# A change to a kernel

A Trainium2 kernel in raw Bass. Each change is traced through the code before it is run; then its result is given, and at the end why.

## The inputs

The reference program's inputs, by name, type and shape:

~~~text
x: float32 [32, 96, 48, 48]
L0_conv_in_proj_w: float32 [96, 96]
L0_conv_in_proj_b: float32 [96]
L0_conv_skip_w: float32 [1, 1, 5]
L0_conv_skip_b: float32 [1]
L0_conv_conv2d_w: float32 [96, 1, 3, 3]
L0_conv_conv2d_b: float32 [96]
L0_conv_local_w: float32 [96, 1, 3, 3]
L0_conv_local_b: float32 [96]
L0_conv_bn_gamma: float32 [96]
L0_conv_bn_beta: float32 [96]
L0_conv_x_proj_w: float32 [2, 38, 96]
L0_conv_dt_projs_w: float32 [2, 96, 6]
L0_conv_dt_projs_b: float32 [2, 96]
L0_conv_A_logs: float32 [192, 16]
L0_conv_Ds: float32 [192]
L0_conv_norm_gamma: float32 [96]
L0_conv_norm_beta: float32 [96]
L0_conv_out_proj_w: float32 [96, 96]
L0_conv_out_proj_b: float32 [96]
L0_ffn_W1: float32 [384, 96]
L0_ffn_b1: float32 [384]
L0_ffn_W2: float32 [96, 384]
L0_ffn_b2: float32 [96]
L1_conv_weight: float32 [96, 96, 3, 3]
L1_conv_bias: float32 [96]
L1_conv_offset_w: float32 [18, 96, 3, 3]
L1_conv_offset_b: float32 [18]
L1_conv_mask_w: float32 [9, 96, 3, 3]
L1_conv_mask_b: float32 [9]
L1_ffn_W1: float32 [384, 96]
L1_ffn_b1: float32 [384]
L1_ffn_W2: float32 [96, 384]
L1_ffn_b2: float32 [96]
~~~

## The kernel

This version passes the check below. Parts that the changes do not touch are left out, as marked.

~~~python
import numpy as np
import concourse.bass as bass
from concourse import mybir
from contextlib import ExitStack
F32 = mybir.dt.float32
BF16 = mybir.dt.bfloat16
F16 = mybir.dt.float16
FP8 = mybir.dt.float8e5
I32 = mybir.dt.int32
ALU = mybir.AluOpType
ACT = mybir.ActivationFunctionType
AX = mybir.AxisListType
IMAGES, C, H, W = 32, 96, 48, 48
L = H * W
PH, PW = H + 2, W + 2
CH = 8 * W
NCH = L // CH
P = 128
NT = L // P
K, N, DTR = 2, 16, 6
SC = 2 * CH
NSC = L // SC
HID = 4 * C
NHID = HID // P
TAPS = 9
CENTRE = (H // 2) * W + W // 2
MAGIC = 1.5 * 2.0 ** 23
LOG_MAX = 78.28
# ... lines 29 to 34 stand in the diff
    c = {}
    c["ident"] = np.eye(P, dtype=np.float32)
    c["centring"] = (np.eye(C) - 1.0 / C).astype(np.float32)
    c["mean"] = np.full((C, C), 1.0 / C, np.float32)
    c["ones"] = np.ones((P, P), np.float32)
    j, i = np.meshgrid(np.arange(P), np.arange(P), indexing="ij")
    c["before"] = (j < i).astype(np.float32)
# ... lines 42 to 52 left out
    c["border"] = np.ones((1, PH, PW), np.float32)
    c["border"][:, 0] = c["border"][:, -1] = 0
# ... lines 55 to 60 stand in the diff
    return ap.rearrange("p (u v) -> p u v", v=CH)
def build_program(nc, I, out, B=IMAGES):
    with ExitStack() as top:
        def sbt(ctx, name, shape, dt=F32):
            return ctx.enter_context(nc.sbuf_tensor(name, shape, dt))
        def sems(ctx, *names):
            got = {n: ctx.enter_context(nc.semaphore(n)) for n in names}
            return got
        ps = top.enter_context(nc.psum_tensor("ps", [P, 8, 512], F32))
        sorted_dram = nc.dram_tensor("sorted_rows", [L, C], F32, kind="Internal").ap()
        yrows_dram = nc.dram_tensor("scan_rows", [L, C], F32, kind="Internal").ap()
        local_dram = nc.dram_tensor("local_all", [B, C, L], F32, kind="Internal").ap()
        c_dram = nc.dram_tensor("c_rows", [2, N, SC], F32, kind="Internal").ap()
        mamba_dram = nc.dram_tensor("mamba_all", [B, C, L], F32, kind="Internal").ap()
# ... lines 75 to 89 stand in the diff
        b2h = [sb(f"b2h{i}", [C, 1], FP8) for i in range(2)]
        zsum = sb("zsum", [C, B])
        gate = sb("gate", [C, B])
        stats = sb("stats", [C, B * NCH, 6])
        bn_scale = sb("bn_scale", [C, 1])
# ... lines 95 to 106 stand in the diff
        COL = {n: i for i, n in enumerate(
            ["conv_b", "local_b", "bn_g", "bn_b", "dt_b0", "dt_b1", "ds0", "ds1", "n_g", "n_b", "out_b", "skip_b",
             "def_b", "ds"])}
        col = {n: cols[:, i:i + 1] for n, i in COL.items()}
        skip_w = cols[:, 20:25]
        conv_w = cols[:, 30:39]
        local_w = cols[:, 40:49]
# ... lines 114 to 138 left out
        with ExitStack() as ctx:
            aug = sbt(ctx, "aug", [C, C + 1])
            scaled = sbt(ctx, "scaled", [C, TAPS, C + 1])
            shifts = sbt(ctx, "shifts", [C, 5, C])
            pickf = sbt(ctx, "pickf", [C, NG, P])
# ... lines 144 to 161 stand in the diff
                def _(sp):
                    for dst, name in loads:
                        sp.dma_start(flat(dst), I[name]).then_inc(S["w_loaded"], 16)
                    for j, g, k in spread:
                        src = I["a_log"][g * GS:(g + 1) * GS, k * N + j:(k + 1) * N:NG]
                        sp.dma_start(a_log[j * GS:(j + 1) * GS, k, :, g], src, allow_slow_non_contiguous=True).then_inc(S["w_loaded"], 16)
                @block.tensor
                def _(pe):
                    pe.wait_ge(S["w_loaded"], 16 * (len(loads) + len(spread)))
                    pe.wait_ge(S["w_scaled"], 1)
                    for t in range(TAPS):
                        m = pe.transpose(ps[0:C + 1, t // 4, (t % 4) * C:(t % 4 + 1) * C], scaled[:, t, :], ident[0:C, 0:C])
                    m.then_inc(S["w_turned"], 1)
                    for k in range(K):
                        m = pe.matmul(ps[0:C, 4 + k, 0:C], xp_dt[:, k, :], dt_w[:, k, :], start=True, stop=True)
                    m.then_inc(S["w_dtprod"], 1)
                @block.scalar
                def _(act):
                    act.wait_ge(S["w_loaded"], 16 * (len(loads) + len(spread)))
                    act.wait_ge(S["w_cap"], 1)
# ... lines 182 to 187 stand in the diff
                    act.activation(pick[:], pickf[:], ACT.Copy)
# ... lines 189 to 201 stand in the diff
                    dve.wait_ge(S["w_loaded"], 16 * (len(loads) + len(spread)))
                    dve.tensor_scalar(a_log[:], a_log[:], LOG_MAX, None, ALU.min).then_inc(S["w_cap"], 1)
                    for t in range(TAPS):
# ... lines 205 to 211 stand in the diff
                                                 in1=band[:], op0=ALU.mult, op1=ALU.add).then_inc(S["w_band"], 1)
                    dve.tensor_tensor(col["ds"], col["ds0"], col["ds1"], ALU.add)
                    dve.tensor_scalar(col["n_g"], col["n_g"], -0.5 / C, None, ALU.mult)
                    for i in range(2):
                        dve.tensor_copy(b1h[i][:], b1f[i][:], saturate=False)
                        dve.tensor_copy(b2h[i][:], b2f[i][:], saturate=False).then_inc(S["w_dve"], 1)
                    dve.wait_ge(S["w_dve"], 2)
# ... lines 219 to 222 left out
        with ExitStack() as loop:
            M = pass_one_memory(sbt, loop)
            S = sems(loop, "n_x", "n_ctr", "n_sq", "n_var", "n_inv", "n_xn", "n_conv", "n_silu", "n_pad", "a_step", "v_step",
# ... lines 226 to 230 left out
                     *[f"s_dtr{g}" for g in range(CG)], *[f"s_dxr{g}" for g in range(CG)],
                     *[f"s_crep{i}" for i in range(CRING)],
                     "s_breps", "s_decay", "s_carried", "s_drive", "s_scanned", "s_weighted",
                     "s_added", "s_y", "s_yturned", "s_yrows", "s_ystored",
# ... lines 235 to 241 stand in the diff
                        mamba=mamba_dram, c=c_dram)
            with ExitStack() as ctx:
                F = sems(top, "f_border")
                with nc.Block() as block:
                    @block.sync
                    def _(sp):
                        sp.dma_start(M["xn"][C:C + 1].rearrange("p a b -> p (a b)"), I["border"]).then_inc(F["f_border"], 16)
# ... lines 249 to 266 left out
            if B - 3 >= LAPS:
                with nc.Fori(0, (B - 3) // LAPS, hint_back_edge=True) as group:
                    image = LAPS * group + alone
# ... lines 270 to 273 left out
        with ExitStack() as ctx:
# ... lines 275 to 278 left out
            S = sems(top, "m_mv", "m_dev", "m_inv", "m_scale", "m_prod", "m_z", "m_zs", "m_max", "m_diff", "m_exp",
                     "m_sum", "m_mean")
            tmp = sbt(ctx, "tmp_bn", [C, 2])
            with nc.Block() as block:
                @block.vector
                def _(dve):
                    dve.bn_aggr(mv[:], stats[:].rearrange("p a b -> p (a b)")).then_inc(S["m_mv"], 1)
                    dve.tensor_scalar(zsum[:], zsum[:], 1.0 / L, None, ALU.mult).then_inc(S["m_mean"], 1)
# ... lines 287 to 289 left out
                    dve.tensor_tensor(bn_scale[:], tmp[:, 0:1], col["bn_g"], ALU.mult).then_inc(S["m_scale"], 1)
                    dve.wait_ge(S["m_scale"], 1)
                    dve.tensor_tensor(tmp[:, 1:2], mv[:, 0:1], bn_scale[:], ALU.mult).then_inc(S["m_prod"], 1)
# ... lines 293 to 303 left out
                def _(act):
                    act.wait_ge(S["m_mv"], 1)
                    act.activation(tmp[:, 0:1], mv[:, 1:2], ACT.Sqrt, bias=eps5[0:C]).then_inc(S["m_dev"], 1)
# ... lines 307 to 313 left out
                    pe.matmul(ps[0:C, 0, 0:B], band[:], zsum[:], start=True, stop=True).then_inc(S["m_z"], 1)
            nc.all_engine_barrier()
# ... lines 316 to 322 stand in the diff
            names = ("p_local", "p_mamba", "p_x", "p_silu", "p_gate", "p_mix", "p_proj", "p_x1", "p_ctr1", "p_sq1", "p_var1", "p_rs1",
                     "p_xq1", "p_hid", "p_rnd", "p_bias", "p_quant", "p_lin1", "p_yr1", "p_yb1", "p_x2",
# ... lines 325 to 329 left out
            S = sems(loop, *names)
            got = [S[f"p_got{i}"] for i in range(GRING)]
            own = [s for s in S.values() if s not in got]
            with ExitStack() as ctx:
                Z = sems(top, "z_set", "z_done")
                zero_rows = sbt(ctx, "zero_rows", [PH, CORNERS * C])
                with nc.Block() as block:
                    @block.vector
# ... lines 338 to 343 stand in the diff
                    @block.sync
                    def _(sp):
                        sp.wait_ge(Z["z_set"], 3)
                        for table in tables:
                            for r in range(PH):
# ... lines 349 to 355 stand in the diff
                                     allow_slow_non_contiguous=True).then_inc(Z["z_done"], 16)
# ... lines 357 to 363 stand in the diff
            pass_two(nc, ps, S, M, weights, dram, B + 3, lambda r: 0 <= r - 2 < B,
                     lambda r: r - 2)
            clear(own, got)
Q = K * NSC
NG, CG = 4, 3
GS = C // CG
ROUND = NG * CG
STEPS = Q * ROUND
HC = 4
# ... lines 373 to 396 left out
def pass_one_memory(sbt, ctx):
    b = lambda name, shape, dt=F32: sbt(ctx, name, shape, dt)
# ... lines 399 to 405 stand in the diff
        rank_o=b("rank_o", [P, NT], I32), rank_s=b("rank_s", [P, NT], I32), rank_e=b("rank_e", [P, NT], I32),
        xs=b("xs", [C, L]), y=b("y", [C, L]),
        mag=b("mag", [C, SC]), one_e=b("one_e", [C, SC]), rel=b("rel", [C, SC]), rest=b("rest", [C, SC]),
        bq=b("bq", [C, 2, SC], BF16), cq=b("cq", [2 * N, SC]),
        dtr=b("dtr", [P, 2, CG, SC]), dxr=b("dxr", [P, 2, CG, SC]), crep=b("crep", [P, CRING, SC]),
        decay=b("decay", [P, 3, SC]), h=b("h", [P, HR, SC]), hc=b("hc", [P, HC, SC]), carry=b("carry", [P, 2, ROUND]))
def pass_one(nc, ps, S, M, Wt, dram, e_image, s_image, o_image, n_image, laps):
# ... lines 413 to 415 left out
    BY, BS, BV = 0, 6, 7
    col, ident = Wt["col"], Wt["ident"]
    x, xn, xpad, sim, rows, unit = (M[n] for n in ("x", "xn", "xpad", "sim", "rows", "unit"))
    inv, newton, squares = (M["work"][:, i, :] for i in range(3))
    eout = (M["eout"][:], M["work"][:, 0:2, :].rearrange("p a b -> p (a b)"))
# ... lines 421 to 425 left out
    dtr, dxr, crep, decay, h, hc = (M[n] for n in ("dtr", "dxr", "crep", "decay", "h", "hc"))
    chunk = lambda c: slice(c * CH, (c + 1) * CH)
    third = lambda c: slice(c * SC, (c + 1) * SC)
    flat = ps[:].rearrange("p b c -> p (b c)")
    def wide(first, parts, n=SC):
        return flat[0:parts, first * 512:first * 512 + n]
    pieces = [(0, 512), (512, SC)]
    def direction(q):
        q = q % Q
        return q // NSC, (q % NSC if q < NSC else NSC - 1 - q % NSC)
# ... lines 436 to 457 left out
    each.update(o_rows=NCH + 1, n_x=16, s_rows=16, s_ystored=16 * len(backs), s_y=Q, s_dtx=R, s_relu=R, s_r1=R,
                o_stored=16 * NCH, o_scatter=16 * NT, e_gather=16 * NT, e_saved0=32, e_saved1=16)
    def past(name):
        return lap[0] * each[name]
    def before(q):
# ... lines 463 to 476 left out
    def bank_of(kind, i):
        return 2 + 2 * (use[lap[0], kind, i] % 2)
    def wait_free(pe, kind, i):
# ... lines 480 to 482 left out
        i, kind, n = order_of_use[at - 2]
        name = {"dt": "s_relu", "bc": "s_r1", "step": "s_scanned", "back": "s_yrows", "eback": "e_out",
                "seq": "s_xs"}[kind]
        pe.wait_ge(S[name], each[name] * i + (rounds.index(n) if kind in ("dt", "bc") else n) + 1)
# ... lines 487 to 494 left out
    with nc.Block() as block:
        @block.sync
        def _(sp):
            def spread(q, src, rep, done):
                for g in range(CG):
                    for j in range(NG):
                        sp.dma_start(rep[j * GS:(j + 1) * GS, q % 2, g, :],
                                     src[g * GS:(g + 1) * GS, :]).then_inc(S[f"{done}{g}"], 16)
            def spread_steps(q):
                sp.wait_ge(S["s_sum"], before(q) + 1)
# ... lines 505 to 507 left out
                sp.wait_ge(S["s_dtx"], before(q) + 1)
                spread(q, mag, dxr, "s_dxr")
            def spread_c(g):
# ... lines 511 to 513 left out
                if g >= CRING:
                    sp.wait_ge(S["s_weighted"], CG * (g - CRING + 1))
# ... lines 516 to 519 left out
            def store_c(q):
                sp.wait_ge(S["s_cq"], before(q) + 1)
# ... lines 522 to 568 left out
        def _(pe):
            def steps_of(q):
                wait_free(pe, "dt", q)
                if q == Q:
                    pe.wait_ge(S["s_xs"], past("s_xs") + 1)
# ... lines 574 to 586 stand in the diff
                if not E or i:
                    pe.wait_ge(S["s_y"], past("s_y") + i - E + NSC + 1)
# ... lines 589 to 612 left out
            def replicate(s):
                q, ng, cg = cut(s)
# ... lines 615 to 617 left out
                for a, b in pieces:
                    m = pe.matmul(wide(bank_of("step", s), P)[:, a:b], Wt["pick"][:, ng, :], bq[:, q % 2, a:b],
                                  start=True, stop=True)
                m.then_inc(S["s_breps"], 1)
            def add_state(v):
                q, ng, cg = cut(v)
                pe.wait_ge(S["s_weighted"], v + 1)
# ... lines 625 to 631 stand in the diff
                c, part = sub_chunk(s, NORM, 3)
                if c is not None and part == 0:
                    if c == 0:
                        pe.wait_ge(S["n_x"], past("n_x") + 16)
                        if E:
                            pe.wait_ge(S["e_saved1"], past("e_saved1") + 16)
                        if O:
# ... lines 639 to 649 stand in the diff
                        pe.wait_ge(S["n_xn"], past("n_xn") + min(c + 2, NCH))
                        if c >= 1:
                            pe.wait_ge(S["n_silu"], past("n_silu") + c)
# ... lines 653 to 659 stand in the diff
                        m.then_inc(S["n_conv"], 1)
            def order(s):
# ... lines 662 to 697 left out
            def local_conv(s):
                c, part = sub_chunk(s, LOCAL, LPARTS)
                if c is not None and part < LPARTS - 1:
                    if part == 0 and c >= 1:
                        pe.wait_ge(S["o_local"], past("o_local") + c)
                    elif part == 0 and lap[0]:
# ... lines 704 to 710 stand in the diff
                        m.then_inc(S["o_lconv"], 1)
# ... lines 712 to 735 left out
        def _(act):
            act.preload_act_table_set("natural_log_exp_and_others")
            steps = [0]
            def magnitude(q):
# ... lines 740 to 745 left out
                act.activation(mag[:], wide(bank_of("dt", q), C), ACT.Abs, bias=bias).then_inc(S["s_abs"], 1)
# ... lines 747 to 749 left out
                act.activation(rel[:], wide(bank_of("dt", q), C), ACT.Relu, bias=bias).then_inc(S["s_relu"], 1)
# ... lines 751 to 755 left out
                act.activation(one_e[:], mag[:], ACT.Identity, bias=Wt["ones"][0:C, 0:1]).then_inc(S["s_one"], 1)
            def logarithm(q):
                act.wait_ge(S["s_err"], before(q) + 1)
                act.activation(one_e[:], one_e[:], ACT.Ln).then_inc(S["s_log"], 1)
            def inputs(q):
# ... lines 761 to 766 left out
                act.activation(bq[:, q % 2, :], wide(bank_of("bc", q), C), ACT.Copy).then_inc(S["s_hi"], 1)
                act.activation(cq[:], wide(bank_of("bc", q), 2 * N), ACT.Copy).then_inc(S["s_cq"], 1)
            def middle(q):
                act.wait_ge(S["s_r1"], before(q) + 1)
                act.activation(bq[32:64, q % 2, :], rest[32:64, :], ACT.Copy)
                act.activation(bq[64:96, q % 2, :], rest[64:96, :], ACT.Copy).then_inc(S["s_mid"], 1)
            def lower(q):
                act.wait_ge(S["s_r2"], before(q) + 1)
                act.activation(bq[64:96, q % 2, :], rest[64:96, :], ACT.Copy).then_inc(S["s_lo"], 1)
            def rows_of(i):
# ... lines 777 to 783 left out
                act.activation(srows[:, TPS * c + 5, :], at[:, 512:512 + C], ACT.Copy).then_inc(S["s_yrows"], 1)
            def sequence(i):
# ... lines 786 to 789 left out
                act.activation(xs[:, third(i)], wide(bank_of("seq", i), C), ACT.Copy).then_inc(S["s_xs"], 1)
            def decays(s):
                q, ng, cg = cut(s)
                if ng == 0 and (q >= 1 or lap[0]):
                    act.wait_ge(S[f"s_dtr{cg}"], 16 * NG * (R * lap[0] + q))
                if past("s_scanned") + s >= 3:
                    act.wait_ge(S["s_scanned"], past("s_scanned") + s - 2)
                act.activation(decay[:, s % 3, :], dtr[:, q % 2, cg, :], ACT.Exp,
                               scale=Wt["a_neg"][:, direction(q)[0], ng, cg:cg + 1]).then_inc(S["s_decay"], 1)
# ... lines 799 to 925 left out
        def _(dve):
# ... lines 927 to 936 left out
                dve.tensor_tensor(rest[:], wide(bank_of("bc", q), C), bq[:, q % 2, :],
                                  ALU.subtract).then_inc(S["s_r1"], 1)
            def drives(s):
                q, ng, cg = cut(s)
# ... lines 941 to 945 left out
            def recurrence(v):
                q, ng, cg = cut(v)
# ... lines 948 to 954 left out
                first = 0.0
                if q % NSC:
                    dve.wait_ge(S["s_carried"], kept_until(v - ROUND))
                    first = carry[:, (q - 1) % 2, v % ROUND:v % ROUND + 1]
# ... lines 959 to 967 left out
                    dve.scalar_tensor_tensor(out=y[:, part], in0=xs[:, part], scalar=col["ds"],
                                             in1=wide(BY, C), op0=ALU.mult, op1=ALU.add).then_inc(S["s_y"], 1)
# ... lines 970 to 1081 left out
        def _(pool):
# ... lines 1083 to 1090 left out
            def step_inputs(q):
                pool.wait_ge(S["s_sum"], before(q) + 1)
                pool.tensor_tensor(mag[:], rel[:], xs[:, span(q)], ALU.mult).then_inc(S["s_dtx"], 1)
            def remainder_low(q):
                pool.wait_ge(S["s_mid"], before(q) + 1)
# ... lines 1096 to 1107 left out
            def ties(s):
                t, _ = sub_chunk(s, O_CMP, 1, NT)
                if t is not None:
# ... lines 1111 to 1119 left out
                    pool.tensor_scalar(M["same"][:], sim[:, t * P:(t + 1) * P], M["dist"][:, t:t + 1], None,
                                       ALU.is_equal).then_inc(S["o_same"], 1)
                    pool.wait_ge(S["o_same"], past("o_same") + t + 1)
                    pool.tensor_tensor(M["tie"][:, t % 2, :], M["same"][:], Wt["before"][:],
                                       ALU.mult).then_inc(S["o_tie"], 1)
            def pad(s):
                c, part = sub_chunk(s, CONV + 3, 3)
                if c is not None and part == 0:
# ... lines 1128 to 1130 left out
                    pool.tensor_copy(xpad[:, 1 + 8 * c:9 + 8 * c, 1:1 + W],
                                     x[:, chunk(c)].rearrange("p (r x) -> p r x", x=W)).then_inc(S["n_pad"], 1)
# ... lines 1133 to 1144 left out
            for i, s, v in steps_of_lap():
                if O:
                    ties(s)
                if Sc:
# ... lines 1149 to 1152 left out
                    if v >= HC:
                        pool.wait_ge(S["s_added"], v - HC + 1)
                    pool.tensor_tensor(hc[:, v % HC, :], h[:, v % HR, :], crep[:, g % CRING, :],
                                       ALU.mult).then_inc(S["s_weighted"], 1)
# ... lines 1157 to 1178 left out
NPT = L // PT
ROWT = CH // PT
SPLIT = 4
WTILES = 12
def pass_two_memory(sbt, ctx):
# ... lines 1184 to 1190 stand in the diff
        h16=b("h16", [P, 2, NHID, CH], F16), r16=b("r16", [P, 2, NHID, CH], F16), hq=b("hq", [P, 2, NHID, CH], FP8),
        y16=b("y16", [C, 2, CH], F16), z16=b("z16", [C, 2, CH], F16),
# ... lines 1193 to 1196 left out
        G=b("G", [P, GRING, TAPS, CORNERS * C]), cols=b("cols_t", [C, 2, TAPS, CH]), x3=b("x3", [C, L]))
def pass_two(nc, ps, S, M, Wt, dram, stages, has, image):
# ... lines 1199 to 1201 left out
    BM, BN, BV, BH, BT, BW = 0, 1, 2, 3, 5, 7
    col, ident = Wt["col"], Wt["ident"]
    part = lambda c: slice(c * CH, (c + 1) * CH)
    h16, r16, hq, y16, z16 = M["h16"], M["r16"], M["hq"], M["y16"], M["z16"]
# ... lines 1206 to 1215 left out
    def of_e(w):
        r, c = divmod(w - 2, NCH)
        return (r, c) if has(r) else None
# ... lines 1219 to 1246 left out
    def slot(g):
        return g % GRING
# ... lines 1249 to 1254 left out
    KIND = {"c": 0, "e": 1}
# ... lines 1256 to 1259 left out
    def positions(dve, first, last, idx, wts, splits):
# ... lines 1261 to 1279 left out
        dve.tensor_scalar(idx[:, r], up[:, 0], float(PW + 1), None, ALU.add).then_inc(S["p_idx"], 1)
# ... lines 1281 to 1287 left out
    with nc.Block() as block:
        @block.sync
        def _(sp):
            outs = stored = 0
            for w in range(PERIODS):
                c, d, f, n = of_c(w), of_d(w), of_f(w), next_one(w)
                if w % NCH == LASTP - 1 and n is not None:
                    if c is not None:
                        sp.wait_ge(S["p_mix"], nth(of_c, w) + 1)
                    sp.dma_start(M["local"][:], dram["local"][image(n)]).then_inc(S["p_local"], 16)
                    if c is not None:
                        sp.wait_ge(S["p_proj"], nth(of_c, w) + 1)
                    sp.dma_start(M["mix"][:], dram["mamba"][image(n)]).then_inc(S["p_mamba"], 16)
# ... lines 1301 to 1312 left out
                if f is not None:
# ... lines 1314 to 1316 left out
                    sp.dma_start(dram["out"][image(f[0])][:, part(f[1])], M["x3"][:, part(f[1])]).then_inc(S["p_out"], 16)
                    outs += 1
                if w % NCH == LASTP - 1 and n is not None:
                    if c is not None:
                        sp.wait_ge(S["p_x2"], nth(of_c, w) + 1)
                    sp.dma_start(M["x_t"][:], dram["x"][image(n)]).then_inc(S["p_x"], 16)
# ... lines 1323 to 1327 left out
        def _(pool):
            for g in issued:
# ... lines 1330 to 1337 left out
                for k in range(TAPS):
                    pool.indirect_dma_start(M["G"][:, slot(g), k, :], None, table(r),
                                            bass.IndirectOffsetOnAxis(M["idx"][side(r)][:, t, k:k + 1], 0)
                                            ).then_inc(S[f"p_got{slot(g)}"], 16)
# ... lines 1342 to 1346 left out
        def _(pe):
            def turn_samples(t, part):
                n = 3 * turned_before(t) + part
                if t >= 1:
                    pe.wait_ge(S["p_prod"], 2 * nth(of_tile, t - 1) + min(part, 1) + 1)
# ... lines 1352 to 1358 stand in the diff
                pe.wait_ge(S["p_cols"], 3 * (turned_before(TILES * w) + 1))
                if nth(of_e, w):
                    pe.wait_ge(S["p_xq3"], nth(of_e, w))
                if of_d(w) is not None:
                    pe.wait_ge(S["p_row"], nth(of_d, w) + 1)
# ... lines 1364 to 1381 stand in the diff
                    pe.wait_ge(S[ready], n + 1)
                for j in range(half * NHID // 2, (half + 1) * NHID // 2):
                    u = NHID * i + j
# ... lines 1385 to 1388 left out
            def second(kind, w, w2, done):
# ... lines 1390 to 1396 stand in the diff
                c, d, e, f = of_c(w), of_d(w), of_e(w), of_f(w)
                q = of_q(w) if 6 <= u < 11 else None
                nc_, nd, ne, nf, nq = nth(of_c, w), nth(of_d, w), nth(of_e, w), nth(of_f, w), nth(of_q, w)
# ... lines 1400 to 1404 left out
                if u == 0 and f is not None:
# ... lines 1406 to 1409 left out
                    second("e", w - 1, Wt["w2q"][1], "p_lin3")
                if u == 1 and c is not None:
                    pe.wait_ge(S["p_mix"], nc_ + 1)
                    if w % NCH == LASTP:
# ... lines 1414 to 1420 stand in the diff
                    if ne:
# ... lines 1422 to 1424 left out
                    for r in range(ROWT):
                        m = pe.transpose(ps[0:PT, BN, r * C:(r + 1) * C], M["xflat"][:, r * PT:(r + 1) * PT],
# ... lines 1427 to 1482 left out
        def _(act):
            act.preload_act_table_set("natural_log_exp_and_others")
            def columns(t, third):
# ... lines 1486 to 1489 left out
                if v % TILES == 0 and third == 0 and in_stages(of_e, w):
                    act.wait_ge(S["p_conv"], nth(of_e, w) + 1)
                k = min(4, TAPS - 4 * third)
                act.activation(M["cols"][:, e % 2, 4 * third:4 * third + k, (v % TILES) * P:(v % TILES + 1) * P],
                               ps[0:C, BT + n % 2, 0:k * P].rearrange("p (a b) -> p a b", b=P),
                               ACT.Copy).then_inc(S["p_cols"], 1)
            def square(n, c, bank, sq):
                act.wait_ge(S["p_ctr" + n], c + 1)
                act.activation(sq[:], ps[0:C, bank, 0:CH], ACT.Square).then_inc(S["p_sq" + n], 1)
            def inverse(n, c, rs, eps):
                act.wait_ge(S["p_var" + n], c + 1)
                act.activation(rs[:], ps[0:C, BV, 0:CH], ACT.Ln, bias=eps[0:C]).then_inc(S["p_step"], 1)
# ... lines 1502 to 1504 left out
            def rounded(kind, w, half):
                i = turn[kind, w]
                for j in range(half * NHID // 2, (half + 1) * NHID // 2):
                    act.wait_ge(S["p_hid"], NHID * i + j + 1)
                    act.activation(h16[:, KIND[kind], j, :], ps[:, BH + (NHID * i + j) % 2, 0:CH],
                                   ACT.Copy).then_inc(S["p_rnd"], 1)
            def quantized(kind, w):
                act.wait_ge(S["p_bias"], turn[kind, w] + 1)
# ... lines 1513 to 1516 left out
            for w, u in places:
# ... lines 1518 to 1559 left out
                if u == 8 and c is not None:
                    act.wait_ge(S["p_lin1"], nc_ + 1)
                    act.activation(y16[:, 0, :], ps[0:C, BV, 0:CH], ACT.Copy).then_inc(S["p_yr1"], 1)
# ... lines 1563 to 1570 left out
                if w % NCH == LASTP - 1 and u == 11 and next_one(w) is not None:
                    act.wait_ge(S["p_local"], 16 * (next_before(w) + 1))
                    act.activation(M["local"][:], M["local"][:], ACT.Silu, bias=Wt["bn_shift"][:],
                                   scale=Wt["bn_scale"][:]).then_inc(S["p_silu"], 1)
                    act.preload_act_table_set("natural_log_exp_and_others")
        @block.vector
        def _(dve):
# ... lines 1578 to 1584 left out
            def multiply(g, half):
                r, t = of_tile(g)
                at = 2 * nth(of_tile, g) + half
                if half == 0 and g >= AHEAD:
                    dve.wait_ge(S[f"p_got{slot(g)}"], 16 * TAPS * landed(g))
# ... lines 1590 to 1597 left out
                dve.tensor_tensor(acc[:, 0:n], rows[:, :, 0], by[:, :, 0:1].to_broadcast([P, n, C]),
                                  ALU.mult).then_inc(S["p_half"], 1)
                dve.tensor_tensor(rows[:, :, 1:], rows[:, :, 1:],
                                  by[:, :, 1:].unsqueeze(3).to_broadcast([P, n, CORNERS - 1, C]),
                                  ALU.mult).then_inc(S["p_mul"], 1)
# ... lines 1603 to 1613 left out
            def take(w):
                r, c = of_e(w)
                dve.wait_ge(S["p_conv"], nth(of_e, w) + 1)
# ... lines 1617 to 1620 left out
            def normalize(n, c, bank, rs, dst, done, **cast):
                dve.wait_ge(S["p_rs" + n], c + 1)
                dve.tensor_tensor(dst[:], ps[0:C, bank, 0:CH], rs[:], ALU.mult, **cast).then_inc(S[done], 1)
            def biased(kind, w, b1):
                dve.wait_ge(S["p_rnd"], NHID * (turn[kind, w] + 1))
                if turn_before(kind, w):
                    dve.wait_ge(S["p_quant"], NHID * turn_before(kind, w))
# ... lines 1628 to 1636 left out
            for w, u in places:
                c, d, e, f = of_c(w), of_d(w), of_e(w), of_f(w)
                nc_, nd, ne, nf = nth(of_c, w), nth(of_d, w), nth(of_e, w), nth(of_f, w)
                k, p = divmod(w, NCH)
                t, sub = TILES * w + u // SUBS, u % SUBS
# ... lines 1642 to 1648 stand in the diff
                        dve.wait_ge(S["p_pad"], nd)
                        dve.wait_ge(S["p_turn"], nd)
                    if in_stages(of_c, w - 1):
                        dve.wait_ge(S["p_rs2"], nc_)
                    dve.tensor_tensor(M["xflat"][:], ps[0:C, BM, 0:CH], M["rs"][:], ALU.mult).then_inc(S["p_xn"], 1)
# ... lines 1654 to 1657 left out
                    dve.tensor_tensor(M["mix"][:, part(c[1])], M["mix"][:, part(c[1])], M["local"][:, part(c[1])],
                                      ALU.add).then_inc(S["p_mix"], 1)
# ... lines 1660 to 1689 left out
def lay_out(inputs):
# ... lines 1691 to 1704 left out
    cols = np.zeros((C, 64), np.float32)
    ds = g[z + "Ds"].reshape(K, C)
# ... lines 1707 to 1724 left out
def kernel(**inputs):
# ... lines 1726 to 1729 left out
    I = {k: nc.dram_tensor(f"in_{k}", v.shape, mybir.dt.from_np(v.dtype), kind="ExternalInput").ap()
# ... lines 1731 to 1735 left out
~~~

## The check

Each version is built for the chip and then run in the instruction-level simulator with its race detector on. The run must end, and the outputs must be finite and agree with the reference within bounds. A version can fail by a data race, a semaphore race, a deadlock, NaN or inf, wrong values, a read of memory that it has not written, or a refusal by the build. The simulator fills memory that was never written with NaN and refuses most reads of bytes that still belong to an earlier tile.

## Change 1, to the kernel above

~~~diff
--- before.py
+++ after.py
@@ -29,6 +29,7 @@
 GRING = 4
 AHEAD = 2
 CORNERS = 4
+PAD = P - C
 TABLES = 3
 LAPS = 14
 def shape_constants():
@@ -55,6 +56,8 @@
     c["border"][:, :, 0] = c["border"][:, :, -1] = 0
     c["border"] = c["border"].reshape(1, PH * PW)
     return c
+def widened(w, k=0):
+    return w[:, k * C:k * C + P]
 def banks(ps, first, parts, n):
     return ps[0:parts, first:first + n // CH, 0:CH]
 def halves(ap):
@@ -75,15 +78,15 @@
         tables = [nc.dram_tensor(f"corners_{i}", [PH * PW, CORNERS * C], F32, kind="Internal").ap() for i in range(TABLES)]
         sb = lambda name, shape, dt=F32: sbt(top, name, shape, dt)
         ident = sb("ident", [P, P])
-        centring = sb("centring", [C, C])
-        mean = sb("mean", [C, C])
+        norms = sb("norms", [C, 2 * C + PAD])
+        centring, mean = norms[:, 0:C], norms[:, C:2 * C]
         eps6 = sb("eps6", [P, 1])
         eps5 = sb("eps5", [P, 1])
         w_out = sb("w_out", [C, C])
         cols = sb("cols", [C, 64])
         band = sb("band", [C, C])
         w1q = [sb(f"w1q{i}", [C, HID], FP8) for i in range(2)]
-        w2q = [sb(f"w2q{i}", [P, NHID, C], FP8) for i in range(2)]
+        w2q = [sb(f"w2q{i}", [P, NHID * C + PAD], FP8) for i in range(2)]
         b1q = [sb(f"b1q{i}", [P, NHID]) for i in range(2)]
         b2q = [sb(f"b2q{i}", [C, 1]) for i in range(2)]
         b1h = [sb(f"b1h{i}", [P, NHID], FP8) for i in range(2)]
@@ -95,12 +98,11 @@
         bn_shift = sb("bn_shift", [C, 1])
         early = top.enter_context(ExitStack())
         first = lambda name, shape, dt=F32: sbt(early, name, shape, dt)
-        w_dt = first("w_dt", [C, K, C])
-        w_bc = first("w_bc", [C, K, C])
         pick = first("pick", [C, NG, P], BF16)
-        sel = first("sel", [P, CG, C])
-        w_conv = first("w_conv", [C + 1, TAPS, C])
-        w_local = first("w_local", [C, TAPS, C])
+        sel = first("sel", [P, CG * C + PAD])
+        mats = first("mats", [C + 1, 2 * (K + TAPS) * C + PAD])
+        w_dt, w_bc = mats[0:C], mats[0:C, K * C:]
+        w_conv, w_local = mats[:, 2 * K * C:], mats[0:C, (2 * K + TAPS) * C:]
         a_neg = first("a_neg", [P, K, NG, CG])
         before = first("before", [P, P])
         ones = first("ones", [P, P])
@@ -144,18 +146,18 @@
             xp_dt = sbt(ctx, "xp_dt", [DTR, K, C])
             dt_w = sbt(ctx, "dt_w", [DTR, K, C])
             w1f = [sbt(ctx, f"w1f{i}", [C, HID]) for i in range(2)]
-            w2f = [sbt(ctx, f"w2f{i}", [P, NHID, C]) for i in range(2)]
+            w2f = [sbt(ctx, f"w2f{i}", [P, NHID * C + PAD]) for i in range(2)]
             b1f = [sbt(ctx, f"b1f{i}", [P, NHID]) for i in range(2)]
             b2f = [sbt(ctx, f"b2f{i}", [C, 1]) for i in range(2)]
             a_log = sbt(ctx, "a_log", [P, K, NG, CG])
-            S = sems(top, "w_loaded", "w_scaled", "w_turned", "w_act", "w_dve", "w_dtprod", "w_band", "w_cap")
-            loads = [(ident, "ident"), (centring, "centring"), (mean, "mean"), (w_out, "w_out"), (w_bc, "w_bc"),
+            S = sems(top, "w_loaded", "w_scaled", "w_turned", "w_act", "w_dve", "w_dtprod", "w_band", "w_cap", "w_pad")
+            loads = [(ident, "ident"), (centring, "centring"), (mean, "mean"), (w_out, "w_out"), (w_bc[:, 0:K * C], "w_bc"),
                      (pickf, "pick"), (aug, "w_in"), (cols, "cols"),
                      (before, "before"), (ones, "ones"), (shifts, "shifts"), (xp_dt, "xp_dt"), (dt_w, "dt_w"),
-                     (sel, "sel")]
+                     (sel[:, 0:CG * C], "sel")]
             spread = [(j, g, k) for j in range(NG) for g in range(CG) for k in range(K)]
             for i in range(2):
-                loads += [(w1f[i], f"w1_{i}"), (w2f[i], f"w2_{i}"), (b1f[i], f"b1_{i}"), (b2f[i], f"b2_{i}")]
+                loads += [(w1f[i], f"w1_{i}"), (w2f[i][:, 0:NHID * C], f"w2_{i}"), (b1f[i], f"b1_{i}"), (b2f[i], f"b2_{i}")]
             flat = lambda t: t[:] if len(t.shape) == 2 else t[:].rearrange("p a b -> p (a b)")
             with nc.Block() as block:
                 @block.sync
@@ -182,6 +184,7 @@
                     act.activation(a_neg[:], a_log[:], ACT.Exp).then_inc(S["w_act"], 1)
                     act.wait_ge(S["w_act"], 1)
                     act.mul(a_neg[:], a_neg[:], -1.0)
+                    act.wait_ge(S["w_pad"], 1)
                     for i in range(2):
                         act.activation(w1q[i][:], w1f[i][:], ACT.Copy, saturate=False)
                         act.activation(w2q[i][:], w2f[i][:], ACT.Copy, saturate=False)
@@ -189,13 +192,16 @@
                     act.wait_ge(S["w_turned"], 1)
                     for g in range(3):
                         n = min(4, TAPS - 4 * g)
-                        act.activation(w_conv[:, 4 * g:4 * g + n, :],
-                                       ps[0:C + 1, g, 0:n * C].rearrange("p (a b) -> p a b", b=C), ACT.Copy)
+                        act.activation(w_conv[:, 4 * g * C:(4 * g + n) * C], ps[0:C + 1, g, 0:n * C], ACT.Copy)
                     act.wait_ge(S["w_dtprod"], 1)
                     for k in range(K):
-                        act.activation(w_dt[:, k, :], ps[0:C, 4 + k, 0:C], ACT.Copy)
+                        act.activation(w_dt[:, k * C:(k + 1) * C], ps[0:C, 4 + k, 0:C], ACT.Copy)
                 @block.vector
                 def _(dve):
+                    for w in (norms, sel, mats, *w2f):
+                        m = dve.memset(w[:, w.shape[1] - PAD:], 0.0)
+                    m = dve.memset(mats[C:C + 1, (2 * K + TAPS) * C:], 0.0)
+                    m.then_inc(S["w_pad"], 1)
                     dve.memset(eps6[:], 1e-6)
                     dve.memset(eps5[:], 1e-5)
                     dve.memset(band[:], 0.0).then_inc(S["w_band"], 1)
@@ -205,7 +211,7 @@
                         m = dve.tensor_scalar(scaled[:, t, :], aug[:], conv_w[:, t:t + 1], None, ALU.mult)
                     m.then_inc(S["w_scaled"], 1)
                     for t in range(TAPS):
-                        dve.tensor_scalar(w_local[:, t, :], ident[0:C, 0:C], local_w[:, t:t + 1], None, ALU.mult)
+                        dve.tensor_scalar(w_local[:, t * C:(t + 1) * C], ident[0:C, 0:C], local_w[:, t:t + 1], None, ALU.mult)
                     for k in range(5):
                         dve.wait_ge(S["w_band"], k + 1)
                         dve.scalar_tensor_tensor(out=band[:], in0=shifts[:, k, :], scalar=skip_w[:, k:k + 1],
@@ -235,7 +241,7 @@
                      "e_gather", "e_sq", "e_var", "e_root", "e_inv", "e_norm", "e_back", "e_out", "e_saved0", "e_saved1", "r_kept")
             dma = [S["o_scatter"], S["e_gather"]]
             own = [s for s in S.values() if s not in dma]
-            weights = dict(ident=ident, centring=centring, mean=mean, ones=ones, before=before, w_conv=w_conv,
+            weights = dict(ident=ident, centring=centring, norms=norms, ones=ones, before=before, w_conv=w_conv,
                            w_local=w_local, w_bc=w_bc, w_dt=w_dt, pick=pick, sel=sel, col=col, a_neg=a_neg, eps5=eps5,
                            eps6=eps6, zsum=zsum, stats=stats)
             dram = dict(x=I["x"], sorted=sorted_dram, yrows=yrows_dram, local=local_dram,
@@ -316,7 +322,7 @@
         early.close()
         with ExitStack() as loop:
             M = pass_two_memory(sbt, loop)
-            w_def = sbt(loop, "w_def", [C, TAPS, C])
+            w_def = sbt(loop, "w_def", [C, TAPS * C + PAD])
             w_off = sbt(loop, "w_off", [C, TAPS, GS])
             off_bias = sbt(loop, "off_bias", [C, 1])
             sel_off = sbt(loop, "sel_off", [C, 3 * TAPS])
@@ -338,6 +344,8 @@
                     def _(dve):
                         dve.memset(w_off[:], 0.0).then_inc(Z["z_set"], 1)
                         dve.memset(off_bias[:], 0.0).then_inc(Z["z_set"], 1)
+                        dve.memset(w_def[:, TAPS * C:], 0.0)
+                        dve.memset(M["wg"][:, C:], 0.0)
                         dve.memset(zero_rows[:], 0.0).then_inc(Z["z_set"], 1)
                         dve.memset(M["xn"][:, 0:PH:PH - 1, :], 0.0)
                         dve.memset(M["xn"][:, 1:PH - 1, 0:PW:PW - 1], 0.0)
@@ -349,7 +357,7 @@
                                 sp.dma_start(table[r * PW:(r + 1) * PW], zero_rows[:]).then_inc(Z["z_done"], 16)
                         sp.dma_start(M["base"][:, 0].rearrange("p a b -> p (a b)"), I["base_y"]).then_inc(Z["z_done"], 16)
                         sp.dma_start(M["base"][:, 1].rearrange("p a b -> p (a b)"), I["base_x"]).then_inc(Z["z_done"], 16)
-                        sp.dma_start(flat(w_def), I["w_def"]).then_inc(Z["z_done"], 16)
+                        sp.dma_start(w_def[:, 0:TAPS * C], I["w_def"]).then_inc(Z["z_done"], 16)
                         sp.dma_start(w_off[:, :, 0:3 * TAPS],
                                      I["w_off"].rearrange("c (k o) -> c k o", o=3 * TAPS)).then_inc(Z["z_done"], 16)
                         sp.dma_start(off_bias[0:3 * TAPS], I["cols"][0:3 * TAPS, 50:51],
@@ -357,7 +365,7 @@
                         sp.dma_start(sel_off[:], I["sel_off"]).then_inc(Z["z_done"], 16)
                         sp.wait_ge(Z["z_done"], 16 * (TABLES * PH + 6))
                 nc.all_engine_barrier()
-            weights = dict(ident=ident, centring=centring, mean=mean, eps5=eps5, eps6=eps6, w_out=w_out, gate=gate,
+            weights = dict(ident=ident, centring=centring, norms=norms, eps5=eps5, eps6=eps6, w_out=w_out, gate=gate,
                            bn_scale=bn_scale, bn_shift=bn_shift, col=col, w1q=w1q, w2q=w2q, b1q=b1q, b2q=b2q,
                            w_off=w_off, off_bias=off_bias, sel_off=sel_off, w_def=w_def)
             dram = dict(x=I["x"], local=local_dram, mamba=mamba_dram, tables=tables, out=out)
@@ -399,7 +407,7 @@
     return dict(
         x=b("x_in", [C, L]), xn=b("xnp", [P, PH, PW]), xpad=b("xcp", [C, PH, PW]), sim=b("sim", [P, L]),
         rows=b("rows", [P, NT + 1, C]), unit=b("unit", [P, NT + 1, C]), cmp=b("cmp", [P, 2, L], BF16),
-        tie=b("tie", [P, 2, P], BF16), same=b("same", [P, P]), one=b("one", [P, 1], BF16), work=b("work", [C, 3, CH]), local=b("local_c", [C, 2, CH]), eout=b("eout", [C, SC]),
+        tie=b("tie", [P, 2, P], BF16), same=b("same", [P, P], BF16), one=b("one", [P, 1], BF16), work=b("work", [C, 3, CH]), local=b("local_c", [C, 2, CH]), eout=b("eout", [C, SC]),
         zpart=b("zpart", [C, NCH]), rlen=b("rlen", [P, NT + 1]), flag=b("flag", [P, NT + 1]), dist=b("dist", [P, NT]),
         not_after=b("not_after", [P, NT]), var_y=b("var_y", [P, NT]),
         inv_y=b("inv_y", [P, NT]), sq_y=b("sq_y", [P, NT]), root_y=b("root_y", [P, NT]),
@@ -574,13 +582,13 @@
                 elif q == 1 and lap[0]:
                     pe.wait_ge(S["s_xs"], past("s_xs"))
                 for a, b in pieces:
-                    m = pe.matmul(wide(bank_of("dt", q), C)[:, a:b], Wt["w_dt"][:, direction(q)[0], :],
+                    m = pe.matmul(wide(bank_of("dt", q), P)[:, a:b], widened(Wt["w_dt"], direction(q)[0]),
                                   xs[:, span(q)][:, a:b], start=True, stop=True)
                 m.then_inc(S["s_dt"], 1)
             def inputs_of(q):
                 wait_free(pe, "bc", q)
                 for a, b in pieces:
-                    m = pe.matmul(wide(bank_of("bc", q), C)[:, a:b], Wt["w_bc"][:, direction(q)[0], :],
+                    m = pe.matmul(wide(bank_of("bc", q), P)[:, a:b], widened(Wt["w_bc"], direction(q)[0]),
                                   xs[:, span(q)][:, a:b], start=True, stop=True)
                 m.then_inc(S["s_bc"], 1)
             def turn_back(i):
@@ -625,7 +633,7 @@
                 if v % ROUND == 0 and q:
                     pe.wait_ge(S["s_y"], q)
                 for a, b in pieces:
-                    m = pe.matmul(wide(BY, C)[:, a:b], Wt["sel"][:, cg, :], hc[:, v % HC, a:b],
+                    m = pe.matmul(wide(BY, P)[:, a:b], widened(Wt["sel"], cg), hc[:, v % HC, a:b],
                                   start=(v % ROUND == 0), stop=(v % ROUND == ROUND - 1))
                 m.then_inc(S["s_added"], 1)
             def normalise(s):
@@ -639,11 +647,11 @@
                             pe.wait_ge(S["o_rank"], past("o_rank") + 1)
                     else:
                         pe.wait_ge(S["n_xn"], past("n_xn") + c)
-                    pe.matmul(ps[0:C, BS, 0:CH], Wt["centring"][:], x[:, chunk(c)],
+                    pe.matmul(ps[:, BS, 0:CH], widened(Wt["norms"]), x[:, chunk(c)],
                               start=True, stop=True).then_inc(S["n_ctr"], 1)
                 if c is not None and part == 1:
                     pe.wait_ge(S["n_sq"], past("n_sq") + c + 1)
-                    pe.matmul(ps[0:C, BS, 0:CH], Wt["mean"][:], squares, start=True, stop=True).then_inc(S["n_var"], 1)
+                    pe.matmul(ps[:, BS, 0:CH], widened(Wt["norms"], 1), squares, start=True, stop=True).then_inc(S["n_var"], 1)
                 c, part = sub_chunk(s, CONV, 3)
                 if c is not None:
                     if part == 0:
@@ -653,7 +661,7 @@
                         elif O:
                             pe.wait_ge(S["o_local"], past("o_local") + NCH)
                     for t in range(3 * part, 3 * part + 3):
-                        m = pe.matmul(ps[0:C, BV, 0:CH], Wt["w_conv"][:, t, :],
+                        m = pe.matmul(ps[:, BV, 0:CH], widened(Wt["w_conv"], t),
                                       xn[0:C + 1, 8 * c + t // 3:8 * c + t // 3 + 8, t % 3:t % 3 + W],
                                       start=(t == 0), stop=(t == TAPS - 1))
                     if part == 2:
@@ -704,7 +712,7 @@
                         pe.wait_ge(S["n_pad"], past("n_pad"))
                         pe.wait_ge(S["n_silu"], past("n_silu"))
                     for t in range(LTAPS * part, min(LTAPS * part + LTAPS, TAPS)):
-                        m = pe.matmul(ps[0:C, BV, 0:CH], Wt["w_local"][:, t, :],
+                        m = pe.matmul(ps[:, BV, 0:CH], widened(Wt["w_local"], t),
                                       xpad[:, 8 * c + t // 3:8 * c + t // 3 + 8, t % 3:t % 3 + W],
                                       start=(t == 0), stop=(t == TAPS - 1))
                     if part == LPARTS - 2:
@@ -1184,7 +1192,7 @@
     b = lambda name, shape, dt=F32: sbt(ctx, name, shape, dt)
     return dict(
         x2=[b("x2_0", [C, L]), b("x2_1", [C, L])], x_t=b("x_t", [C, L]), local=b("local_t", [C, L]),
-        mix=b("mix", [C, L]), wg=b("wg", [C, C]), xn=b("xn2", [C, PH, PW]), xflat=b("xflat", [C, CH]),
+        mix=b("mix", [C, L]), wg=b("wg", [C, P]), xn=b("xn2", [C, PH, PW]), xflat=b("xflat", [C, CH]),
         offc=b("offc", [C, CH]), prow=b("prow", [PT, 2, ROWT, C]), offs=b("offs", [P, NT, 3 * TAPS]),
         sq=b("sq", [C, CH]), rs=b("rs", [C, CH]), sq3=b("sq3", [C, CH]), rs3=b("rs3", [C, CH]),
         xq=b("xq", [C, CH], FP8), xq3=b("xq3", [C, CH], FP8),
@@ -1352,7 +1360,7 @@
                 if n >= 2:
                     pe.wait_ge(S["p_cols"], n - 1)
                 for k in range(4 * part, min(4 * part + 4, TAPS)):
-                    m = pe.transpose(ps[0:C, BT + n % 2, (k % 4) * P:(k % 4 + 1) * P], M["G"][:, slot(t - 1), k, 0:C],
+                    m = pe.transpose(ps[:, BT + n % 2, (k % 4) * P:(k % 4 + 1) * P], M["G"][:, slot(t - 1), k, 0:P],
                                      ident[:])
                 m.then_inc(S["p_tturn"], 1)
             def convolve(w):
@@ -1364,18 +1372,18 @@
                 if split_before(w):
                     pe.wait_ge(S["p_osplit"], split_before(w))
                 for k in range(TAPS):
-                    m = pe.matmul(ps[0:C, BN, 0:CH], Wt["w_def"][:, k, :], M["cols"][:, of_e(w)[1] % 2, k, :],
+                    m = pe.matmul(ps[:, BN, 0:CH], widened(Wt["w_def"], k), M["cols"][:, of_e(w)[1] % 2, k, :],
                                   start=(k == 0), stop=(k == TAPS - 1))
                 m.then_inc(S["p_conv"], 1)
             def norm(n, ready, count, src, bank):
                 pe.wait_ge(S[ready], count)
-                pe.matmul(ps[0:C, bank, 0:CH], Wt["centring"][:], src, start=True, stop=True).then_inc(S["p_ctr" + n], 1)
+                pe.matmul(ps[:, bank, 0:CH], widened(Wt["norms"]), src, start=True, stop=True).then_inc(S["p_ctr" + n], 1)
             def variance(n, c, sq, *before):
                 pe.wait_ge(S["p_sq" + n], c + 1)
                 for name, count in before:
                     if count > 0:
                         pe.wait_ge(S[name], count)
-                pe.matmul(ps[0:C, BV, 0:CH], Wt["mean"][:], sq[:], start=True, stop=True).then_inc(S["p_var" + n], 1)
+                pe.matmul(ps[:, BV, 0:CH], widened(Wt["norms"], 1), sq[:], start=True, stop=True).then_inc(S["p_var" + n], 1)
             def hidden(kind, w, xq, w1, ready, n, half):
                 i = turn[kind, w]
                 if half == 0:
@@ -1390,7 +1398,7 @@
                 if w >= 0:
                     pe.wait_ge(S["p_quant"], NHID * (turn[kind, w] + 1))
                 for j in range(NHID):
-                    m = pe.matmul(ps[0:C, BV, 0:CH], w2[:, j, :], hq[:, KIND[kind], j, :], start=(j == 0),
+                    m = pe.matmul(ps[:, BV, 0:CH], widened(w2, j), hq[:, KIND[kind], j, :], start=(j == 0),
                                   stop=(j == NHID - 1))
                 m.then_inc(S[done], 1)
             for w, u in places:
@@ -1414,7 +1422,7 @@
                         pe.wait_ge(S["p_gate"], next_before(w) + 1)
                     if d is not None:
                         pe.wait_ge(S["p_xn"], nd + 1)
-                    pe.matmul(ps[0:C, BM, 0:CH], M["wg"][:], M["mix"][:, part(c[1])], start=True,
+                    pe.matmul(ps[:, BM, 0:CH], M["wg"][:], M["mix"][:, part(c[1])], start=True,
                               stop=True).then_inc(S["p_proj"], 1)
                 if u == 1 and d is not None:
                     pe.wait_ge(S["p_xn"], nd + 1)
@@ -1642,7 +1650,7 @@
                 if p == LASTP and u == 0 and has(k + 2):
                     if nc_:
                         dve.wait_ge(S["p_proj"], nc_)
-                    dve.tensor_scalar(M["wg"][:], Wt["w_out"][:], Wt["gate"][:, bass.ds(image(k + 2), 1)], None,
+                    dve.tensor_scalar(M["wg"][:, 0:C], Wt["w_out"][:], Wt["gate"][:, bass.ds(image(k + 2), 1)], None,
                                       ALU.mult).then_inc(S["p_gate"], 1)
                 if u == 0 and d is not None:
                     if nd:
~~~

### Trace

1. The hunks in order.
 - `PAD = P - C` is 32, and `widened(w, k)` takes columns k*96 to k*96+128.
 - `centring` and `mean` become views of `norms` [96, 224]; `w2q` becomes [128, 320].
 - `sel` becomes [128, 320]. `w_dt`, `w_bc`, `w_conv` and `w_local` become views of `mats` [97, 2144].
 - `w2f` is padded, `w_pad` is a new semaphore, and three load destinations are sliced.
 - ACT waits on `w_pad`; the `w_conv` and `w_dt` copies are flattened.
 - DVE gains pad memsets; the `w_local` writes are flattened.
 - The dictionaries swap `mean` for `norms`, in both passes.
 - `w_def` becomes [96, 896] and `wg` [96, 128], with pad memsets; the `w_def` load is sliced.
 - `same` becomes BF16.
 - In pass one the dt, bc, state, norm, variance, conv and local matmuls write 128 partitions (banks 2 to 5, BY, BS, BV).
 - In pass two the transpose reads `0:P` of `G`, and the convolve, norm, variance, second and `wg` matmuls write 128 partitions.
 - The gate write goes to `wg[:, 0:C]`.

2. Offsets in `mats`. Its width is 2*11*96+32 = 2144. `w_dt` starts at 0, `w_bc` at 192, `w_conv` at 4*96 = 384, `w_local` at 13*96 = 1248. The data ends at 2112 and the pad is 2112 to 2144.
 - `widened(w_dt, 0)` reads 0 to 128 and k=1 reads 96 to 224, ending in the loaded `w_bc`.
 - `widened(w_bc, 1)` reads 288 to 416, ending in `w_conv` tap 0.
 - `widened(w_conv, 4)` reads 768 to 896; t=8 reads 1152 to 1280, ending in `w_local` tap 0.
 - `widened(w_local, 8)` reads 2016 to 2144, the last column exactly.
 All are in bounds.

3. Is row 96 of `mats` written wherever it is read? Only `w_conv` uses 97 rows. Columns 384 to 1248 come from `w_conv[:, 4 * g * C:(4 * g + n) * C]`, with g=0 giving 0 to 384, g=1 384 to 768 and g=2 768 to 864 within the view. Tap 8 also reads row 96 at 1248 to 1280, which `w_local` (rows 0 to 95) does not write. The line `dve.memset(mats[C:C+1, (2 * K + TAPS) * C:], 0.0)` writes it, starting at partition 96, a quadrant boundary. Row 96 of columns 0 to 384 stays unwritten, but `w_dt` and `w_bc` are `mats[0:C...]`. Closed.

4. That memset overlaps the previous one: the loop wrote `mats[:, 2112:]` on rows 0 to 96, and row 96 is written again. Can two DVE writes of the same bytes without a wait be a race? Both store 0.0, so the value is the same in either order. The Trainium skill's PSUM page calls the VectorE queue strict FIFO, and its VectorE page has the next op wait for the pipe to empty, with the exception it measures being a read after a write. Here nothing reads between the writes. Whether the detector objects to equal writes from one engine is not shown; this remains a small residue, not a finding.

5. The other pads. `for w in (norms, sel, mats, *w2f)` writes the last 32 columns: `norms` 192 to 224, `sel` 288 to 320, each `w2f` 288 to 320. Loads fill the rest: `centring` 0 to 96, `mean` 96 to 192, `sel[:, 0:CG * C]`, `w2f[i][:, 0:NHID * C]`, all disjoint from the pads. `widened(norms, 1)` ends at 224, `widened(sel, 2)` at 320, `widened(w2, 2)` at 320.
 `flat` sees 2-D views and returns `t[:]`; the column counts equal those of the old flattened loads. The number of entries in `loads` is unchanged, so `16 * (len(loads) + len(spread))` still matches.

6. Could ACT read a `w2f` pad too early, or hang? ACT executes `act.wait_ge(S["w_pad"], 1)`. The single increment is on the last of six memsets, issued at the head of the DVE stream with nothing before it to wait for. ACT gave `w_cap` no dependence on itself, so no cycle exists. The five earlier memsets precede the last in DVE's FIFO, with the pipe emptied between. FP8 conversion of 0.0 is exact. Closed.

7. Pass two pads. `dve.memset(w_def[:, TAPS * C:], 0.0)` and `dve.memset(M["wg"][:, C:], 0.0)` stand before `zero_rows`, whose increment is the third of `z_set`; the load `w_def[:, 0:TAPS * C]` is disjoint, and `nc.all_engine_barrier()` follows. `widened(w_def, 8)` is 768 to 896. The gate later rewrites only `wg[:, 0:C]`, so the pad stays zero, and its `p_proj` wait for the previous matmul is still there. Closed.

8. PSUM: 128-partition output. Does it meet an unordered access in quadrant 3? Each widened matmul already wrote quadrants 0 to 2 of the same bank and columns. Any full-height user of these banks had to be ordered with it for those quadrants. For `"dt"` and `"bc"`, `wait_free` waits for the prior user's `s_relu`, `s_r1`, `s_scanned` and so on; use at i waits for use at i-2, the same bank pair. BY is guarded by `pe.wait_ge(S["s_y"], q)` at each v % 12 == 0 after v=0, and start and stop fall at v % 12 == 0 and v % 12 == 11. Only a user confined to partitions 96 to 127 would be new, and none is printed. Sizes: pieces 0 to 512 and 512 to 768 stay each inside one bank; conv is 384 columns.

9. Accumulation bits. The PSUM page says that `first_mm` clears per bank and quadrant. The new quadrant 3 gets the same start and stop as the other quadrants, and its contents are never read: consumers use `wide(bank, C)`, `wide(bank, 2 * N)` or `ps[0:C, ...]`. Output rows are independent, so rows 0 to 95 keep their values.

10. The transpose: `M["G"][:, slot(t - 1), k, 0:P]` reads columns 96 to 127, the start of corner 1. Are these stable?
 - The gather writes all 384 columns; DVE then scales `rows[:, :, 1:]` in place, and the sum follows.
 - PE waits `p_prod >= 2 * nth + min(part, 1) + 1`. For nth=0, part 0 needs 1, parts 1 and 2 need 2. Part 0 uses taps 0 to 3, which with `SPLIT = 4` are half 0; parts 1 and 2 use taps 4 to 8.
 - The sum is left out, but its increment comes after the in-place product of that half.
 - A refill of the slot overwrites columns 0 to 95 as well, so the old wait that protected them protects 96 to 127.
 Output is 128 by 128 with the whole `ident`; ACT reads `ps[0:C, BT + n % 2, ...]`. Values are finite. Closed on the printed part.

11. `same` in BF16: `ALU.is_equal` gives 0 or 1, exact. GpSimd multiplies it by float32 `before` (0 or 1) into BF16 `tie`; all operands are SBUF. Closed.

12. Space. Pass one grows by 128 (`norms`) + 64 (`w2q`) + 128 (`sel`) + 128 (`mats`) = 448 bytes per partition and shrinks 256 through `same`, a net 192. Pass two grows by 128+64+128+128 = 448. `CRING`, `HR` and some buffers are left out, so no total can be formed. The trade of `same` fits a tight but planned budget.

13. Stale names: `mean` leaves both dictionaries. The printed uses in `normalise` and `variance` are converted; others would be in lines left out.

14. Weighing: no certain fault found. The residues are space, the overlapping zero memset and the unseen sum. The riskiest new access is the transpose of corner columns 96 to 127, closed by the `p_prod` wait on the same taps. The forecast is a pass.

Verdict before the run: it passes the check (chance of passing: 81 in 100).

### Result

The version failed with a data race.

~~~text
RaceCondition: Single-core race (core 0)
WRITE(mats) without proper synchronization with prior op WRITE(mats) which is DVE instruction #3, but this WRITE is only synchronized with DVE instructions through #0.
Prior Instruction I-137 : DVE Memset out=[dt.float32@mats_set+2112:[[2144, 97], [1, 32]]] mode=Const constant=0 
Current Instruction I-140 : DVE Memset out=[dt.float32@mats_set+207072:[[2144, 1], [1, 896]]] mode=Const constant=0  update:S[w_pad]++1
~~~

## Trying a fix

The detector names two DVE memsets of `mats`. I-137, DVE instruction #3, is the loop's third: offset 2112, 97 rows, 32 columns. I-140, three memsets later, is the one that carries `w_pad`: 207072 = 96*2144 + 1248, one row, 896 columns, so 1248 to 2144. Both write row 96, columns 2112 to 2144, and no wait stands between them. Step 4 saw this overlap and let it go because both store 0.0, but the check objects to the unordered writes whatever their values. The change added both lines. The writes must become disjoint or ordered. The second is needed only from 1248 to 2112, since the loop covers the rest of row 96; ending it there needs no new semaphore count. The other printed pad memsets overlap no other write.

~~~diff
--- before.py
+++ after.py
@@ -201,5 +201,5 @@
                     for w in (norms, sel, mats, *w2f):
                         m = dve.memset(w[:, w.shape[1] - PAD:], 0.0)
-                    m = dve.memset(mats[C:C + 1, (2 * K + TAPS) * C:], 0.0)
+                    m = dve.memset(mats[C:C + 1, (2 * K + TAPS) * C:2 * (K + TAPS) * C], 0.0)
                     m.then_inc(S["w_pad"], 1)
                     dve.memset(eps6[:], 1e-6)
~~~

The second memset now covers row 96, columns 1248 to 2112, and meets neither the loop's pad nor `w_local` on rows 0 to 95. Row 96 remains written wherever tap 8 of `w_conv` reads it. `w_pad`, its count and every size stay as they were. What remains is a fault that this early stop hid, most likely in the corner columns of the transpose or in a left-out user of quadrant 3. A pass is likelier. Chance of passing: 85 in 100.

The patched version passed the check.

The pass confirms that the two memsets were the reported race and that no further fault shows under this check; the patched version was not run on a chip. The patch cures the overlap without adding order, and gives up no part of the change. The try's "needed only from 1248 to 2112" is too wide: of row 96 there, `widened(w_conv, 8)` reads only 1248 to 1280. The printed code shows no other place to mend.

## Why change 1 failed

The rule comes from the race message: under this check, two VectorE writes of the same bytes need a wait or an explicit drain between them, even with equal data. It does not reach every engine: the printed accumulating matmuls write one PSUM bank in a row with no wait between them, and that code passes. Before the change `w_conv` and `w_local` were separate buffers and neither was zeroed, so no two memsets could meet there.

On a chip this pair could do no harm: both instructions store the constant 0.0, so either order leaves the same bytes (not run).

The trace in hindsight. Step 4 went wrong. It found the exact overlap ("row 96 is written again") and set it aside as "a small residue, not a finding", arguing that both values are zero, that nothing reads between, and that the queue is FIFO. It said that the detector's view of equal writes was not shown, yet it set the overlap aside, and step 14 kept it as a residue and forecast a pass, with no support that the detector weighs values or takes VectorE's issue order as ordering.

The Trainium skill's VectorE page warns that the pipeline flush is not a data-visibility fence and that a next op which is not held starts earlier. The printed code also puts a wait between DVE instructions on one buffer: `band` is zeroed with an increment of `w_band`, and each later accumulation runs after `dve.wait_ge(S["w_band"], k + 1)`. No such wait separates the two `mats` memsets.

Step 6 leaned on the same "pipe emptied" reason for the five earlier memsets. The patched version keeps that arrangement of `w_pad`, so its conclusion stood under the check, though that reason was too weak. Step 10's order of the sum's increment rested on lines left out.

To carry over. When pad fills and row fills are added to one shared buffer, intersect their row and column ranges: under this check two VectorE writes that overlap need a wait or an explicit drain between them, even if both store the same constant; making the ranges disjoint serves as well.
